# A change to a kernel

A Trainium2 kernel in raw Bass. Each change is traced through the code before it is run; then its result is given, and at the end why.

## The inputs

The reference program's inputs, by name, type and shape:

~~~text
x: float32 [16, 64, 512]
ctx_4096: float32 [16, 64, 512]
pos_BxS2: int32 [16, 64]
mask_BxSxS2_ik0: int32 [16, 64, 64]
mask_1x1xSxS2_ff0: float32 [1, 1, 64, 64]
g_xattn: float32 [2]
g_ffn: float32 [2]
L0_xattn_Wq: float32 [512, 4096]
L0_xattn_Wk: float32 [512, 1024]
L0_xattn_Wv: float32 [512, 1024]
L0_xattn_Wo: float32 [4096, 512]
L0_ffn_gate_w: float32 [16, 512]
L0_ffn_u: float32 [896, 512]
L0_ffn_g: float32 [896, 512]
L0_ffn_d: float32 [512, 896]
L1_xattn_Wq: float32 [4096, 512]
L1_xattn_Wk: float32 [1024, 512]
L1_xattn_Wv: float32 [1024, 512]
L1_xattn_Wo: float32 [512, 4096]
L1_xattn_q_norm_w: float32 [128]
L1_xattn_k_norm_w: float32 [128]
L1_ffn_A: float32 [4, 16, 512]
L1_ffn_B: float32 [4, 512, 16]
L1_ffn_Wr: float32 [4, 512]
~~~

## The kernel

This version passes the check below. Parts that the changes do not touch are left out, as marked.

~~~python
from contextlib import ExitStack
import concourse.bass as bass
import numpy as np
from concourse import mybir
P = 128
B, S, E = 16, 64, 512
T = B * S
NT = T // P
KC = E // P
H, G, D = 32, 8, 128
J = H // G
GB = 4
# ... lines 13 to 47 left out
def build(nc, x, ctx_t, pos, mask0, mask1, gate_in, wq0, wq1, wk0, wk1, wv0, wv1, wo0, wo1, up_t, rglu_t, down_t,
# ... lines 49 to 62 left out
    with stack:
# ... lines 64 to 634 left out
        def before_closing(lay, g, h):
            return isinstance(g, int) and (g, h) == (G - 1, 1)
# ... lines 637 to 649 left out
        def att_shift(eng, lay, u):
            c = att[lay]
            eng.wait_ge(*c("s_max", u + 1))
            sc = s_sb.rearrange("p (n k) -> p n k", k=QB)
            eng.tensor_tensor(sc, sc, wide(mx_c[:, :], QB), ALU.subtract).then_inc(c["s_shifted"], 1)
        def att_normalise(eng, lay, u):
            c = att[lay]
            eng.wait_ge(*c("p_rec", u + 1))
            pr = p_sb.rearrange("p (n k) -> p n k", k=QB)
            eng.tensor_tensor(pr, pr, wide(p_rec[:, :], QB), ALU.mult).then_inc(c["p_normed"], 1)
# ... lines 660 to 745 left out
        def att_pe(pe, lay, beside):
# ... lines 747 to 824 left out
            def step(g, h, do_project, do_score, do_finish, next_wq):
                us, up = 2 * g + h - 1, 2 * g + h - 2
                if before_closing(lay, g, h):
# ... lines 828 to 862 left out
                if do_score and lay:
# ... lines 864 to 871 left out
                if do_score and lay == 0:
# ... lines 873 to 929 left out
        def att_act(act, lay, beside):
# ... lines 931 to 981 left out
            def step(g, h, do_project, do_score, do_finish, next_wq):
# ... lines 983 to 1009 left out
                query_ahead = do_score and do_project and lay and h == 0 and not (isinstance(g, int) and g == 1)
                if query_ahead:
                    queries(uq, 0, 0)
                if do_score and lay:
                    norms(us)
                for j in range(J):
                    if second_first_scores(lay, g, h) and j == 2:
                        exponentials(us)
                    if j == (1 + lay if values_ahead(lay, g, h) and not before_closing(lay, g, h) else 3) and do_finish:
                        if lay == 0 and before_closing(lay, g, h):
# ... lines 1020 to 1022 left out
                        if lay and before_closing(lay, g, h):
# ... lines 1024 to 1034 left out
                if do_score and not (before_closing(lay, g, h) or second_first_scores(lay, g, h)):
# ... lines 1036 to 1044 left out
                if lay == 0 and before_closing(lay, g, h):
                    output_copy(up, 0)
                if do_score:
                    probs_high(us)
                if before_closing(lay, g, h):
# ... lines 1050 to 1068 left out
            else:
                lora_x_act(act, 0)
            for n in range(4):
                out_high(last, n)
            beside(1, -1)
            if lay:
                return
            ln_sd(act, lns[1], 0)
            for t in range(PAIRS):
                for i in LN_BESIDE[t]:
                    ln_high(act, lns[1], i)
                beside(1, t)
        def att_pool(pool, lay):
            c = att[lay]
            def wo_low(g, j):
                pool.wait_ge(*c("wo_hi", 4 * g + j + 1))
                hi, lo = wo_parts(lay, g, j)
                nc.gpsimd.tensor_tensor(lo, wo_raw[:, j, :], hi.bitcast(F32), ALU.subtract).then_inc(c["wo_lo"], 1)
            def rotate(u, h, j):
                pool.wait_ge(*c("q_read", 4 * u + j + 1))
                if isinstance(u, int) and (u, j) == (0, 0):
                    pool.wait_ge(kv["k_spilled"], 16 * KEY_SPILLS[4])
                nc.gpsimd.tensor_tensor(qT[:, h, j, :], q_t1[:, j % 2, :], q_t2[:, j % 2, :], ALU.add).then_inc(c["q_rot"], 1)
            def step(g, h, do_project, do_score, do_finish, next_wq):
                uq, us = 2 * g + h, 2 * g + h - 1
                def added(j):
                    if do_project and lay == 0:
                        rotate(uq, h, j)
                def split(wo, wq):
                    for j in wo if do_finish and h == 0 and not (isinstance(g, int) and g == 1) else ():
                        wo_low(g - 1, j)
                    for j in wq if next_wq else ():
                        att_wq_low(pool, lay, g + 1, j)
                if first_scores(lay, g, h):
                    att_shift(pool, lay, us)
                    added(0)
                    split((), (0,))
                    att_normalise(pool, lay, us)
                    added(1)
                    split((), (1,))
                    added(2)
                    split((), (2,))
                    added(3)
                    split((), (3,))
                    return
                if second_first_scores(lay, g, h):
                    for j in range(J):
                        att_wq_low(pool, lay, 1, j)
                    lora_center(pool)
                    return
                if lay and isinstance(g, int) and (g, h) == (0, 0):
                    for j in range(J):
                        wo_low(0, j)
                    return
                if lay == 0 and isinstance(g, int) and (g, h) == (1, 0):
                    added(0)
                    for j in range(J):
                        wo_low(0, j)
                    added(1)
                    att_shift(pool, lay, us)
                    added(2)
                    att_normalise(pool, lay, us)
                    added(3)
                    att_probs_low(pool, lay, us)
                    return
                if lay == 0 and before_closing(lay, g, h):
                    att_shift(pool, lay, us)
                    wo_low(G - 1, 2)
                    added(0)
                    wo_low(G - 1, 3)
                    added(1)
                    att_normalise(pool, lay, us)
                    added(2)
                    added(3)
                    return
                if before_closing(lay, g, h):
                    wo_low(G - 1, 2)
                    wo_low(G - 1, 3)
                split((0, 1), ())
                added(0)
# ... lines 1149 to 1165 stand in the diff
                    wo_low(G - 1, 0)
                    wo_low(G - 1, 1)
                if do_score and lay == 0 and not before_closing(lay, g, h):
                    att_probs_low(pool, lay, us)
            if lay:
                pool.wait_ge(*c("mask_in", 16))
            att_steps(pool, step)
            if lay:
                lora_pool(pool)
            else:
                for t in range(PAIRS - 1):
                    if t == 2:
                        pool.wait_ge(*c("s_shifted", 2 * G))
                    pool.wait_ge(*c("y_added", 4 * (2 * G - 3) + t + 1))
                    nc.gpsimd.tensor_tensor(x_sb[:, PAIRS + t, :], x_sb[:, PAIRS + t, :], wo_raw[:, t, :], ALU.add).then_inc(c["x_part"], 1)
                pool.wait_ge(*c("p_lo", 2 * G))
        def att_dve(dve, lay, beside):
            c = att[lay]
            def rotate(u, h, j):
                n = 4 * u + j
                dve.wait_ge(*c("q_done", n + 1))
                if not (isinstance(u, int) and n < 2):
                    dve.wait_ge(*c("q_rot", n - 1))
                elif n == 0:
                    dve.wait_ge(kv["k_t"], NT * NB)
                tok = slice(h * HALF, (h + 1) * HALF)
                half = D // 2
                nc.vector.tensor_tensor(q_t1[:, j % 2, :], ps_q[j % 2][:, :], cos_q[:, tok], ALU.mult).then_inc(c["q_cos"], 1)
                nc.vector.tensor_tensor(q_t2[0:half, j % 2, :], ps_q[j % 2][half:D, :], sin_q[half:D, tok], ALU.mult).then_inc(c["q_cos"], 1)
                nc.vector.tensor_tensor(q_t2[half:D, j % 2, :], ps_q[j % 2][0:half, :], sin_q[0:half, tok], ALU.mult).then_inc(c["q_read"], 1)
            def turn_scores(u, h):
                dve.wait_ge(*c("scored", u + 1))
                nc.vector.transpose(s_sb[:, :], ps_s[:, :]).then_inc(c["s_turned"], 1)
                if lay == 0 and not (isinstance(u, int) and u == 2 * G - 1):
                    att_mask(dve, lay, u, h)
            def turn_sums(u, h):
                dve.wait_ge(*c("ssq", u + 1))
                nc.vector.transpose(r_t[:, :], sums_bank(h)[:, :]).then_inc(c["ssq_t"], 1)
                if isinstance(u, int) and u == 2 * G - 1:
                    return
                dve.wait_ge(*c("ssq_t", u + 1))
                if not (isinstance(u, int) and u == 0):
                    dve.wait_ge(*c("r_ln", u))
                sums_of = r_t.rearrange("p (n q) -> p n q", q=QB)
                for k in range(4):
                    for qh in range(2):
                        src = 2 * (k // 2) + qh
                        last = nc.vector.tensor_copy(r_s[k * QB:(k + 1) * QB, qh * NQ // 2:(qh + 1) * NQ // 2],
                                                     sums_of[src * QB:(src + 1) * QB, :, 0])
                last.then_inc(c["ssq_all"], 1)
            def scale_scores(u):
                dve.wait_ge(*c("r_q", u + 1))
                dve.wait_ge(*c("s_turned", u + 1))
                sc = s_sb.rearrange("p (n a k) -> p n a k", a=2, k=QB)
                factors = r_q.rearrange("p (a n) -> p n a", a=2).unsqueeze(3).to_broadcast([P, NQ // 2, 2, QB])
                nc.vector.tensor_tensor(sc, sc, factors, ALU.mult).then_inc(c["s_scaled"], 1)
            def with_other(dst, src, op):
                for k in range(4):
                    own, other = slice(k * QB, (k + 1) * QB), slice((k ^ 1) * QB, ((k ^ 1) + 1) * QB)
                    last = nc.vector.tensor_tensor(dst[own, :], src[own, :], src[other, :], op)
                return last
            def maxima(u):
                dve.wait_ge(*c("s_masked", u + 1))
                nc.vector.tensor_reduce(mx_a[:, :], s_sb.rearrange("p (n k) -> p n k", k=QB), AX, ALU.max).then_inc(c["mx_part"], 1)
                dve.wait_ge(*c("mx_part", u + 1))
                with_other(mx_c, mx_a, ALU.max).then_inc(c["s_max"], 1)
            def sums(u):
                dve.wait_ge(*c("p_exp", u + 1))
                nc.vector.tensor_reduce(sm_a[:, :], p_sb.rearrange("p (n k) -> p n k", k=QB), AX, ALU.add).then_inc(c["sm_part"], 1)
                dve.wait_ge(*c("sm_part", u + 1))
                with_other(sm_c, sm_a, ALU.add).then_inc(c["sm_all"], 1)
                dve.wait_ge(*c("sm_all", u + 1))
                nc.vector.reciprocal(p_rec[:, :], sm_c[:, :]).then_inc(c["p_rec"], 1)
            def turn_probs(u):
                dve.wait_ge(*c("p_normed", u + 1))
                if lay == 0 and isinstance(u, int) and u == 0:
                    dve.wait_ge(kv["v_late"], LATE_SPILLS)
                nc.vector.transpose(pT[:, :], p_sb[:, :]).then_inc(c["p_turned"], 1)
            def out_low(u, n):
                half, par = divmod(n, 2)
# ... lines 1246 to 1248 left out
                                        o_hi[part].bitcast(F32), ALU.subtract).then_inc(c["o_lo"], 1)
            def add_output(u, h, t):
                n = 4 * u + t
                dve.wait_ge(*c("y_done", n + 1))
                if not (isinstance(u, int) and u == 0):
                    dve.wait_ge(*c("y_added", 4 * u if not (isinstance(u, int) and u == 2 * G - 2) else 4 * u - 4))
                i = h * PAIRS + t
                if lay == 0 and isinstance(u, int) and u == 2 * G - 1 and t < PAIRS - 1:
                    dve.wait_ge(c["x_part"], t + 1)
                nc.vector.scalar_tensor_tensor(x_sb[:, i, :], out_bank(u, t)[:, :], gates[:, lay:lay + 1], x_sb[:, i, :],
                                               ALU.mult, ALU.add).then_inc(c["y_added"], 1)
            def step(g, h, do_project, do_score, do_finish, next_wq):
                uq, us, up = 2 * g + h, 2 * g + h - 1, 2 * g + h - 2
                if before_closing(lay, g, h):
                    return
                def rotated(j):
                    if do_project and lay == 0:
                        rotate(uq, h, j)
                def end(t):
                    if do_finish:
                        add_output(up, h, t)
                if first_scores(lay, g, h):
                    turn_scores(us, 1 - h)
                    maxima(us)
                    rotated(0)
                    kv_values_lo(dve, LATE, 5)
                    sums(us)
                    rotated(1)
                    kv_values_lo(dve, LATE, 6)
                    kv_values_lo(dve, LATE, 7)
                    rotated(2)
                    rotated(3)
                    turn_probs(us)
                    return
                if second_first_scores(lay, g, h):
                    turn_sums(us, 1 - h)
                    turn_scores(us, 1 - h)
                    scale_scores(us)
                    dve.wait_ge(*c("mask_in", 16))
                    att_mask(dve, lay, us, 1 - h)
                    maxima(us)
                    att_shift(dve, lay, us)
                    sums(us)
                    att_normalise(dve, lay, us)
                    turn_probs(us)
                    turn_sums(us + 1, h)
                    att_probs_low(dve, lay, us)
                    return
                if lay == 0 and isinstance(g, int) and (g, h) == (0, 0):
                    kv_values_lo(dve, LATE, 0)
                    kv_values_lo(dve, LATE, 1)
                    rotated(0)
                    rotated(1)
                    kv_values_lo(dve, LATE, 2)
                    rotated(2)
                    rotated(3)
                    kv_values_lo(dve, LATE, 3)
                    kv_values_lo(dve, LATE, 4)
                    return
                if lay == 0 and isinstance(g, int) and (g, h) == (1, 0):
                    rotated(0)
                    att_probs_low(dve, lay, up)
                    rotated(1)
                    turn_scores(us, 1 - h)
                    out_low(up, 0)
                    out_low(up, 1)
                    maxima(us)
                    rotated(2)
                    out_low(up, 2)
                    out_low(up, 3)
                    sums(us)
                    rotated(3)
                    turn_probs(us)
                    for t in range(PAIRS):
                        end(t)
                    return
                rotated(0)
                if do_score:
                    if lay and not (isinstance(g, int) and (g, h) == (1, 0)):
                        turn_sums(us, 1 - h)
# ... lines 1329 to 1347 stand in the diff
                if do_score:
                    turn_probs(us)
                if lay == 0 and last_group(g, h):
                    turn_scores(2 * G - 2, 0)
                end(3)
                if lay == 0 and last_group(g, h):
                    maxima(2 * G - 2)
                if do_score and lay:
                    att_probs_low(dve, lay, us)
            if lay:
                dve.wait_ge(*c("qk_in", 16))
                nc.vector.tensor_tensor(qk_w[:, :], qk_in[:, 0:1], qk_in[:, 1:2], ALU.mult).then_inc(c["qk_w"], 1)
                ln_stat(dve, lns[2], NT - 1, lambda i: (moe["x_added"], i + 1))
                ln_rs(dve, lns[2], 1)
                ln_second(dve, lns[2])
            att_steps(dve, step)
            last, ln = 2 * G - 1, lns[2 * lay + 1]
            added = lambda i: c("y_added", 2 * (G - 1) * PAIRS + i + 1)
            if lay:
                turn_sums(last - 1, 0)
                turn_scores(last - 1, 0)
                scale_scores(last - 1)
            else:
                rotate(last, 1, 0)
                rotate(last, 1, 1)
                sums(last - 1)
            if lay:
                maxima(last - 1)
            out_low(last - 2, 0)
            out_low(last - 2, 1)
            if lay:
                out_low(last - 2, 2)
                out_low(last - 2, 3)
                sums(last - 1)
                add_output(last - 2, 1, 0)
                turn_sums(last, 1)
                turn_probs(last - 1)
                turn_scores(last, 1)
                scale_scores(last)
                att_probs_low(dve, lay, last - 1)
            else:
                rotate(last, 1, 2)
                rotate(last, 1, 3)
                turn_probs(last - 1)
                out_low(last - 2, 2)
                out_low(last - 2, 3)
                att_probs_low(dve, lay, last - 1)
                turn_scores(last, 1)
            att_mask(dve, lay, last, 1)
            maxima(last)
            att_shift(dve, lay, last)
            out_low(last - 1, 0)
            out_low(last - 1, 1)
            sums(last)
            out_low(last - 1, 2)
            out_low(last - 1, 3)
            att_normalise(dve, lay, last)
            turn_probs(last)
            add_output(last - 1, 0, 0)
            add_output(last - 1, 0, 1)
            att_probs_low(dve, lay, last)
            add_output(last - 2, 1, 3)
            add_output(last - 1, 0, 2)
            ln_stat(dve, ln, 0, added)
            ln_stat(dve, ln, 1, added)
            out_low(last, 0)
            out_low(last, 1)
            ln_stat(dve, ln, 2, added)
            add_output(last - 1, 0, 3)
            ln_stat(dve, ln, 3, added)
            out_low(last, 2)
            out_low(last, 3)
            if lay:
                lora_stats(dve, added)
                return
            add_output(last, 1, 0)
            ln_rs(dve, ln, 0)
            ln_norm(dve, ln, 0)
            ln_norm(dve, ln, 1)
            ln_stat(dve, ln, PAIRS, added)
# ... lines 1428 to 2011 left out
~~~

## The check

Each version is built for the chip and then run in the instruction-level simulator with its race detector on. The run must end, and the outputs must be finite and agree with the reference within bounds. A version can fail by a data race, a semaphore race, a deadlock, NaN or inf, wrong values, a read of memory that it has not written, or a refusal by the build. The simulator fills memory that was never written with NaN and refuses most reads of bytes that still belong to an earlier tile. The race detector takes semaphore waits and drains, with what follows from them, as order. Queue order serves between TensorE's matmuls and transposes, except in the row-tile case below; on another engine it does not order a compute instruction's write after an earlier compute instruction's read, whatever the distance. It also counts as data races, when nothing orders them, two engines on one PSUM bank and 32-partition quadrant, reads included; two matmuls from different row tiles of one tiling mode into one bank and quadrant; and two Pool instructions in which different Q7 cores both read or both write the same 16 partitions, the cores being counted from each operand's start partition. A wait on an engine's compute instruction covers its earlier compute instructions. Most reads of SBUF or PSUM bytes last written under another tensor's name are refused, padding included.

## Change 1, to the kernel above

~~~diff
--- before.py
+++ after.py
@@ -1149,17 +1149,21 @@
                 split((2,), (0,))
                 if do_score and lay:
                     att_mask(pool, lay, us, 1 - h)
+                if lay == 0 and do_score:
+                    att_shift(pool, lay, us)
                 added(1)
                 split((3,), ())
-                if before_closing(lay, g, h) or lay == 0 and do_score:
+                if before_closing(lay, g, h):
                     att_shift(pool, lay, us)
                 added(2)
                 split((), (1,))
                 if lay and do_score and not before_closing(lay, g, h):
                     att_shift(pool, lay, us)
+                if lay == 0 and do_score:
+                    att_normalise(pool, lay, us)
                 added(3)
                 split((), (2,))
-                if do_score:
+                if lay and do_score:
                     att_normalise(pool, lay, us)
                 split((), (3,))
                 if last_group(g, h):
@@ -1329,19 +1333,23 @@
                     turn_scores(us, 1 - h)
                     if lay:
                         scale_scores(us)
+                if lay == 0:
+                    maxima(us)
+                    rotated(1)
                 if do_finish:
                     out_low(up, 0)
                     out_low(up, 1)
-                rotated(1)
-                if do_score:
+                if lay and do_score:
                     maxima(us)
                 rotated(2)
                 if do_finish:
                     out_low(up, 2)
                     out_low(up, 3)
+                if lay == 0:
+                    sums(us)
                 rotated(3)
                 end(0)
-                if do_score:
+                if lay and do_score:
                     sums(us)
                 end(1)
                 end(2)
~~~

### Trace

1. The hunks in order.
- Pool `step`: for `lay == 0` with `do_score`, `att_shift` (`s_sb`, `mx_c`; waits `s_max`, increments `s_shifted`) moves from after `added(1)` and `split((3,), ())` to before them.
- Pool: the old position now serves `before_closing` only.
- Pool: for `lay == 0`, `att_normalise` (`p_sb`, `p_rec`; waits `p_rec`, increments `p_normed`) moves before `added(3)` and `split((), (2,))`. The late one remains for `lay`.
- DVE `step`: for `lay == 0`, `maxima(us)` and `rotated(1)` go before `out_low(up, 0/1)`. `maxima` stays later for `lay`.
- DVE: for `lay == 0`, `sums(us)` goes before `rotated(3)` and `end(0)`. It stays later for `lay`.
No shape, tile, bank or operand is new.

2. Is every call made exactly once? For layer 0, Pool reaches this code only outside (0,1), (1,0) and (7,1), which return earlier. At (0,0) the shift and normalise depend on `do_score`. From (1,1) to (7,0), one shift and one normalise are issued per step. `before_closing` with layer 0 returned above, so no second shift occurs. For layer 1, `before_closing` shifts before `added(2)`, the other scoring steps that reach this code shift after `split((), (1,))`, and `if lay and do_score` normalises. These are the old counts.

3. The DVE `if lay == 0: maxima(us)` and `sums(us)` dropped `do_score`. Could a step without scores reach them, so that unit -1 is processed? Layer 0 (0,0) returns in its own branch, (0,1) is taken by the `first_scores` branch that contains the LATE values, (1,0) returns, and (7,1) returns by `before_closing`. The remaining steps have us = 2g+h-1 from 2 to 13, each of which must be scored once. The tail handles units 14 and 15, apart from `turn_scores(2 * G - 2, 0)` and `maxima(2 * G - 2)` in the last group. Counts match. The step schedule itself is left out.

4. For layer 1, `rotated(1)` vanished from the general path. Its body is `if do_project and lay == 0`, so nothing was lost.

5. Rotation ring, middle trip (3,1): uq = 7, us = 6, up = 5. DVE rotations have n = 28..31 and wait `q_rot` 27, 28, 29, 30. Pool rotations wait `q_read` 29..32.
- DVE: R28, turn_scores(6), mask, maxima(6) gives `s_max` 7, R29 (`q_rot` 28, last step), out_low 0/1, R30 (`q_rot` 29), out_low 2/3, sums(6), R31 (`q_rot` 30).
- Pool: add 28 gives 29, shift(6) on `s_max` 7, add 29 gives 30, add 30 gives 31, normalise(6) on `p_rec` 7, add 31 gives 32.
R30 needs add 28, which Pool issues before the shift. R31 needs add 29, which is before normalise. Between these two engines no cycle forms. The buffer `j % 2` is reused only after the add that read it, by the wait `n - 1`.

6. Does ACT add a cycle? `sums(6)` waits `p_exp` 7, and the general layer 0 exponentials appear to stand after ACT's `for j in range(J)` loop. If that loop needed `q_rot` 32 or a low weight part for j = 2, then Pool would sit in normalise waiting on it for ever. ACT lines are partly left out. Printed steps bear on this: at (0,1) Pool normalises before `added(1)` and `split((), (1,))`, and DVE runs `sums(us)` before `rotated(1)`. At (1,0) Pool normalises before `added(3)` and DVE sums before `rotated(3)`, with `out_low(up, ...)` present. The visible guard excludes neither step from the after-loop block. The new general order demands less of ACT than (0,1) already does, unless the unseen lines treat those steps apart. No printed wait closes a cycle.

7. PE side: may `rotated(1)` wait for a projection that PE issues behind an output matmul needing `o_lo`? R29 waits `q_done` 30, and `ps_q` has two banks, the other one being freed in the previous step by R27. In (1,0) `rotated(1)` already precedes every `out_low`. PE's general order is left out, so this is not shown to cycle. The scores already had to come before R1 in the old order, since `turn_scores` preceded it. `sums` before R31 holds back the bank of j = 3. PE can reach q_done 32 with R29 alone, and old R31 preceded `end(0)`, so projection 3 never depended on `end(0)` of this unit.

8. Races on the score tiles. `turn_scores(6)` overwrites `s_sb` last read by the exponentials of unit 5: DVE waited `p_exp` 6 in `sums(5)` earlier. `with_other(mx_c, ...)` overwrites what Pool's shift(5) read: shift(5), `s_shifted`, ACT, `p_exp` 6, DVE carries the order. `mx_a`, read by the old maximum, is covered by the same chain, as Pool waited for `s_max` 6. Pool's shift(6) waits `s_max` 7, which comes after the mask through `s_masked`. On mask and shift no order has loosened.

9. Races on sums. `sm_a` of unit 5 was read before `sm_all` 6, which DVE waited for. `sm_c` was read by the reciprocal, whose `p_rec` 6 Pool waited on, and DVE then waited `p_normed` 6 in `turn_probs(5)`. The same wait protects `p_rec` from the earlier write now made by `sums(6)`, since `turn_probs(5)` came in the previous step.

10. `pT`: `turn_probs(6)` overwrites bytes that Pool's `att_probs_low(5)` may read. It waits `p_normed` 7, and normalise(6) still follows probs_low(5) on Pool, whose completion covers earlier instructions. ACT's `probs_high(5)` precedes exponentials(6), reached through `p_exp` 7. Ordered.

11. Did somebody use `s_shifted` or `p_normed` to cover an instruction now behind it? The ones that fell behind are adds j = 1 and 3, `wo_low(g-1, 3)` and `att_wq_low(g+1, 2)`. They carry their own `q_rot`, `wo_lo` and `wq_lo` increments. DVE's next R32 waits `q_rot` 31 and R33 waits 32 explicitly. `qT[:, h]` reuse: add 28 overwrites queries of unit 5, and DVE waited `scored` 6 in the previous step's `turn_scores(5)` before R28 raised `q_read` 29. That holds. Readers of the weight parts on PE are left out.

12. Last trip (7,0): us = 13. After `turn_probs(13)`, `turn_scores(14, 0)` writes `s_sb` with `p_exp` 14 already waited in `sums(13)`. `maxima(14)` writes `mx_c` after shift(13) by the same wait. Pool at (7,1) shifts on `s_max` 15, adds j = 0 and 1, then normalises. The tail does rotate 0 and 1 before sums(14). It is consistent.

13. Pool core sharing: shift and normalise move among adds on other tensors. Over all 128 partitions each core keeps its own 16, and no shifted start partition is introduced. The Trainium skill, on the GPSIMD engine, warns about a Pool instruction reading what another core wrote. Shift and normalise get their data through semaphores instead.

14. Weighing: the riskiest change is normalise ahead of `added(3)`, paired with sums ahead of `rotated(3)`, because ACT's loop is unseen. The closing lines are `pool.wait_ge(*c("q_read", ...))`, which needs DVE's rotation of the same j, and `dve.wait_ge(*c("q_rot", n - 1))`, which needs only adds issued earlier, and the (0,1) and (1,0) steps show the same order. The remaining concern is a deadlock through unseen ACT or PE lines. The forecast is a pass.

Verdict before the run: it passes the check (chance of passing: 86 in 100).

### Result

The version passed the check. It also gave the right result on a Trainium2 chip.

## Why change 1 passed

A near version read memory that it had not written, or went out of bounds:

~~~text
RuntimeError: Attempt to read data for sbuf tensor s_sb (id: 95) accessed memory that's potentially conflicting with
  - kw_raw1 (line 62, 
~~~

From that version to this one:

~~~diff
--- before.py
+++ after.py
@@ -1150,5 +1150,5 @@
                 if do_score and lay:
                     att_mask(pool, lay, us, 1 - h)
-                if lay == 0:
+                if lay == 0 and do_score:
                     att_shift(pool, lay, us)
                 added(1)
@@ -1160,5 +1160,5 @@
                 if lay and do_score and not before_closing(lay, g, h):
                     att_shift(pool, lay, us)
-                if lay == 0:
+                if lay == 0 and do_score:
                     att_normalise(pool, lay, us)
                 added(3)
~~~

The place that could most easily break is Pool's layer 0 step at `(0, 0)`. DVE returns there through its own branch, but Pool has no such return for layer 0. Its early exits cover the first scores, `(1, 0)` and the closing step, so `(0, 0)` runs down to the moved calls with `us = 2 * g + h - 1` = -1.

`if lay == 0 and do_score:` keeps the call out, since no unit has scores yet. With `if lay == 0:` alone, `att_shift` asks for `s_max` at u + 1 = 0. That likely passes at once, though the counter helper is left out. It then reads `s_sb` before any `turn_scores` has written it. The near version's message says this: a read of `s_sb` met bytes that still count as `kw_raw1`. Which call raised it is likely the shift, as the normalise touches `p_sb`. Its identical guard prevents the same kind of call on unit -1; that case alone is not run.

The rule comes from the check and the message: most reads of bytes last written under another tensor's name are refused. On DVE the unguarded `maxima(us)` and `sums(us)` are safe because the `(0, 0)` branch returns before them.

The trace in hindsight. The forecast was right. Step 2 decided it: it places (0,0) among the Pool steps that reach the moved calls and says that there they "depend on `do_score`". Step 3 closes the DVE side by that engine's own return at (0,0). Step 14 named another place, normalise ahead of `added(3)`, as the riskiest, and did not name the guard again. Steps 6, 7 and 11 rested on left-out ACT and PE lines, and step 3 on the left-out step schedule and first-scores test. The pass settles the deadlock doubts of 6 and 7 and shows no race on the weight parts of 11; the chip run also gave right values.

To carry over. When per-unit calls are moved or their guard is rewritten in a software-pipelined step, check for each engine separately whether the first step, with unit -1, still reaches them, because an early return on one engine does not protect another. A wait for u + 1 = 0 may hold nothing back there.
